# A change to a kernel

A Trainium2 kernel in raw Bass. Each change is traced through the code before it is run; then its result is given, and at the end why.

## The inputs

From the reference program:

~~~python
kernel_name = 'mk_audio_tower_d1_tok_audfeat512_r4_c4c472'
~~~

The reference program's inputs, by name, type and shape:

~~~text
x: float32 [32, 125, 23]
L0_tok_W: float32 [128, 115]
L0_tok_b: float32 [128]
L0_tok_gamma: float32 [128]
L0_tok_beta: float32 [128]
L0_attn_edge_index: int32 [2, 8192]
L0_attn_edge_attr: float32 [8192, 3]
L0_attn_q_w: float32 [128, 128]
L0_attn_q_b: float32 [128]
L0_attn_k_w: float32 [128, 128]
L0_attn_k_b: float32 [128]
L0_attn_v_w: float32 [128, 128]
L0_attn_v_b: float32 [128]
L0_attn_o_w: float32 [128, 128]
L0_attn_o_b: float32 [128]
L0_attn_eb_w: float32 [8, 3]
L0_attn_eb_b: float32 [8]
L0_ffn_Wr: float32 [128, 8]
L0_ffn_br: float32 [8]
L0_ffn_W1: float32 [8, 128, 512]
L0_ffn_b1: float32 [8, 512]
L0_ffn_W2: float32 [8, 512, 128]
L0_ffn_b2: float32 [8, 128]
~~~

## The kernel

This version passes the check below. Parts that the changes do not touch are left out, as marked.

~~~python
from contextlib import ExitStack
import numpy as np
import concourse.bass as bass
from concourse import mybir
F32 = mybir.dt.float32
BF16 = mybir.dt.bfloat16
I32 = mybir.dt.int32
ALU = mybir.AluOpType
ACT = mybir.ActivationFunctionType
AX = mybir.AxisListType
EPS = 1e-5
B, TF, DI = 32, 125, 23
CTX = 5
L = TF - CTX + 1
N = B * L
# ... lines 16 to 25 left out
NEDGE = 8192
EF = NEDGE // 128
EG = 8
E, F = 8, 512
FC = F // 128
NT = (N + E * 127) // 128
RING = 12
NOROW = 8192
CAP = 4352
EARLY = 5
WX = E + D + 1
ROW = 2 * D + 2
GROUPS = tuple((b, 4) for b in range(0, B, 4))
# ... lines 39 to 45 stand in the diff
        def sb(name, shape, dt=F32):
            return ctx.enter_context(nc.sbuf_tensor(name, shape, dt))
        def sem(name):
            return ctx.enter_context(nc.semaphore(name))
        region_d = nc.dram_tensor("region_d", [E * CAP, ROW], F32, kind="Internal").ap()
        psS = ctx.enter_context(nc.psum_tensor("psS", [128, 4, 512], F32))
        psO = ctx.enter_context(nc.psum_tensor("psO", [128, 512], F32))
        psU = ctx.enter_context(nc.psum_tensor("psU", [128, 512], F32))
        psB = ctx.enter_context(nc.psum_tensor("psB", [128, 2, 512], F32))
        banks = [psS[:, 0, :], psS[:, 1, :], psS[:, 2, :], psS[:, 3, :], psO[:, :], psU[:, :],
                 psB[:, 0, :], psB[:, 1, :]]
        ident = sb("ident", [128, 128])
        before = sb("before", [128, 128], BF16)
        ones_bf = sb("ones_bf", [128, 128], BF16)
        slot_iota = sb("slot_iota", [128, 128], BF16)
        rank8 = sb("rank8", [128, E])
        tile_iota = sb("tile_iota", [1, NT1])
        tile_rows = sb("tile_rows", [1, NT1])
        part_rows = sb("part_rows", [128, 1])
# ... lines 65 to 67 left out
        ones_e = sb("ones_e", [128, E])
# ... lines 69 to 145 left out
        seen = sb("seen", [128, NG + 1, E], BF16)
        picked_row = sb("picked_row", [128, 4, E])
        pos = sb("pos", [128, B], I32)
        early_n = sb("early_n", [128, E], I32)
        early_f = sb("early_f", [128, 2, E])
        early_to = sb("early_to", [128, E + 1])
        early_t = sb("early_t", [128, E + 1])
# ... lines 153 to 158 stand in the diff
        rest_t = sb("rest_t", [128, 2, E])
        base_e = sb("base_e", [128, E])
        lim = sb("lim", [128, 2, E])
        skip = sb("skip", [128, E])
        past = sb("past", [128, 3, E])
        slot = sb("slot", [128, 5])
        place = sb("place", [128, 3])
        eid = sb("eid", [1, NT], I32)
        row0 = sb("row0", [1, NT], I32)
        again = sb("again", [128, NT2], BF16)
        part0 = sb("part0", [128, 1])
        mask = sb("mask", [128, NT], I32)
        sidx = sb("sidx", [128, NT], I32)
# ... lines 172 to 178 left out
        l_x, l_tokW, l_proj, l_edges, l_cols, l_rows, l_ffn, l_attr, l_qkb, l_wr = map(
            sem, "l_x l_tokW l_proj l_edges l_cols l_rows l_ffn l_attr l_qkb l_wr".split())
        s_power, s_colio, s_seen = sem("s_power"), sem("s_colio"), sem("s_seen")
        a_keyT, a_1h, a_bits = sem("a_keyT"), sem("a_1h"), sem("a_bits")
        s_const, s_ident = sem("s_const"), sem("s_ident")
        s_rowset = sem("s_rowset")
        a_wt, a_w4, a_xt, a_y, a_bias = map(sem, "a_wt a_w4 a_xt a_y a_bias".split())
        a_wts, a_pat, a_relu, a_bst = map(sem, "a_wts a_pat a_relu a_bst".split())
        a_var, a_rstd, a_pool, a_ac = map(sem, "a_var a_rstd a_pool a_ac".split())
        a_chain, a_keyed, a_biasT, a_lasti, a_bpad, a_addk, a_vbm, a_vbo, a_ob, a_cen, a_wrc, a_owp, a_owx = map(
            sem, "a_chain a_keyed a_biasT a_lasti a_bpad a_addk a_vbm a_vbo a_ob a_cen a_wrc a_owp a_owx".split())
        s_S, s_nT, s_ST, s_PV, s_bT, s_OT, s_P = map(sem, "s_S s_nT s_ST s_PV s_bT s_OT s_P".split())
        s_h0, s_xn_T, s_k, s_q, s_V = map(sem, "s_h0 s_xn_T s_k s_q s_V".split())
        s_max, s_rd, s_on, s_qm, s_h1, s_sq2, s_x2 = map(sem, "s_max s_rd s_on s_qm s_h1 s_sq2 s_x2".split())
        s_kT, s_Vs, s_lg, s_sq1 = map(sem, "s_kT s_Vs s_lg s_sq1".split())
        s_exp, s_OTs, s_oT, s_h0T, s_h0k, s_xT, s_qs = map(sem, "s_exp s_OTs s_oT s_h0T s_h0k s_xT s_qs".split())
        s_v1, s_r1, s_xn, s_h0b, s_v2, s_r2 = map(sem, "s_v1 s_r1 s_xn s_h0b s_v2 s_r2".split())
        s_top = sem("s_top")
        r_oh, r_sum, r_seen, r_rank, r_pick, r_pos, r_cnt, r_chain, r_eid, r_row, r_again, r_mask, f_si = map(
# ... lines 198 to 203 stand in the diff
        f_Xt, f_xT, f_L1, f_hA, f_hV, f_L2, f_rs, f_y = map(
            sem, "f_Xt f_xT f_L1 f_hA f_hV f_L2 f_rs f_y".split())
        f_b1, f_b1T, f_w1 = sem("f_b1"), sem("f_b1T"), sem("f_w1")
        s_pause = sem("s_pause")
# ... lines 208 to 210 left out
        STEPS = B + 5
        def ranked(g):
            b0, nb = GROUPS[g]
            return b0 + nb + (5 if b0 + nb <= B - 8 else 6 if b0 + nb < B else 4)
        COUNT = ranked(EARLY - 1) + 1
        ALONG = STEPS - B
# ... lines 217 to 223 stand in the diff
            return psB[:, 1, 0:D] if s < 3 or s % 2 == 0 else psO[:, 0:D]
        def rank_bank(g):
            return psO[:, :] if g < NG - 2 else psB[:, 1, :] if g == NG - 2 else psU[:, :]
        def score_half(turned):
# ... lines 228 to 230 left out
        def _(sp):
            sp.dma_start(edge_i[:, :, :], edge_index.rearrange("a (f p) -> f a p", p=128)).then_inc(l_edges, 16)
            sp.dma_start(tokW_sb[:, :], tok_W).then_inc(l_tokW, 16)
            for n, w in enumerate((q_w, k_w, v_w, o_w)):
                sp.dma_start(proj_in[:, n, :], w).then_inc(l_proj, 16)
            sp.dma_start(Wr_sb[:, :], Wr).then_inc(l_wr, 16)
            for n, v in enumerate((tok_b, gamma, beta, v_b, o_b)):
                sp.dma_start(col3[:, n:n + 1], v.rearrange("(p a) -> p a", a=1)).then_inc(l_cols, 16)
            sp.wait_ge(s_rowset, 4)
# ... lines 240 to 242 left out
            for t, v in ((br_bc, br), (ebb_bc, eb_b)):
                sp.dma_start(t[:, :], v.partition_broadcast(128)).then_inc(l_rows, 16)
            sp.dma_start(ebw_bc[:, :], eb_w.rearrange("h k -> (h k)").partition_broadcast(128)).then_inc(l_rows, 16)
            sp.dma_start(b2_bc[:, :], b2.rearrange("e d -> (e d)").partition_broadcast(128)).then_inc(l_rows, 16)
            sp.wait_ge(l_attr, 16)
            sp.dma_start(W1_sb[:, :].rearrange("d (e f) -> d e f", e=E), W1.rearrange("e d f -> d e f")).then_inc(l_ffn, 16)
            sp.dma_start(W2_sb[:, :].rearrange("h (g o) -> h g o", o=D),
                         W2.rearrange("e (c h) o -> h (e c) o", h=128)).then_inc(l_ffn, 16)
            sp.dma_start(b1_in[:, :], b1.rearrange("e (c h) -> (e c) h", h=128)).then_inc(l_ffn, 16)
            sp.wait_ge(s_pads, 2)
            sp.dma_start(region_d[0:E * CAP, :].rearrange("(e r) c -> r e c", r=CAP)[0:128, :, :],
                         pads[:, :].unsqueeze(1).to_broadcast([128, E, ROW])).then_inc(d_pads, 16)
            def first_row(s):
                return sp.value_load(row0[0:1, s:s + 1], min_val=0, max_val=E * CAP - 128)
            def load_rows(s, first):
                u = s % RING
                if s >= RING:
                    sp.wait_ge(f_rs, s - RING + 1)
                sp.dma_start(xg[:, u, :], region_d[bass.ds(first, 128), :]).then_inc(f_ld[u], 16)
            sp.wait_ge(r_row, 1)
            first = first_row(0)
            sp.wait_ge(d_early, 16 * B1)
            sp.wait_ge(d_pads, 16)
            load_rows(0, first)
            for s in range(1, NT1):
# ... lines 268 to 276 stand in the diff
        @block.gpsimd
        def _(pool):
            pool.memset(ident[:, :], 0.0).then_inc(s_ident, 1)
            pool.wait_ge(s_ident, 1)
# ... lines 281 to 289 left out
            pool.memset(ones_bf[:, :], 1.0).then_inc(s_const, 1)
            pool.memset(ones_e[:, :], 1.0).then_inc(s_const, 1)
# ... lines 292 to 301 left out
            pool.iota(tile_iota[:, :], pattern=[[1, NT1]], base=0, channel_multiplier=0, **fl).then_inc(s_const, 1)
            pool.iota(tile_rows[:, :], pattern=[[128, NT1]], base=0, channel_multiplier=0, **fl).then_inc(s_const, 1)
# ... lines 304 to 314 left out
            pool.iota(col_iota[:, :], pattern=[[1, EF * EG]], base=1, channel_multiplier=0, **fl).then_inc(s_colio, 1)
            pool.iota(part0[:, :], pattern=[[0, 1]], base=0, channel_multiplier=1, **fl).then_inc(s_colio, 1)
            pool.iota(seen[:, :, :], pattern=[[0, NG + 1], [CAP, E]], base=0, channel_multiplier=0, **fl).then_inc(s_seen, 1)
            pool.wait_ge(s_seen, 1)
            pool.affine_select(out=seen[:, :, :], in_=seen[:, :, :], compare_op=ALU.is_ge, fill=0.0, base=-L,
                               pattern=[[0, NG + 1], [0, E]], channel_multiplier=1).then_inc(s_seen, 1)
            pool.iota(base_e[:, :], pattern=[[CAP, E]], base=0, channel_multiplier=0, **fl).then_inc(s_colio, 1)
# ... lines 322 to 328 stand in the diff
                      channel_multiplier=1).then_inc(s_rowid, 1)
            pool.wait_ge(a_var, 1)
            pool.tensor_scalar(bn_r[:, 0:1], bn_mv[:, 1:2], 1.0, EPS, ALU.mult, ALU.add).then_inc(a_pool, 1)
# ... lines 332 to 334 left out
            pool.indirect_dma_start(attr[0:L, :], None, edge_attr, bass.IndirectOffsetOnAxis(last_i[0:L, 0:1], 0),
                                    bounds_check=NEDGE - 1, oob_is_err=False).then_inc(l_attr, 16)
            def norm1(p):
                pool.wait_ge(s_sq1, 2 * p + 2)
                pool.tensor_scalar(var1[0:L, :], ss1[0:L, :], 1.0 / D, EPS, ALU.mult, ALU.add).then_inc(s_v1, 1)
# ... lines 340 to 346 left out
                pool.tensor_scalar(xn[0:L, 0, :], h0k[0:L, p % 2, 0, E:E + D], rs1[0:L, 0:1], 0.0, ALU.mult, ALU.add).then_inc(s_xn, 1)
                pool.tensor_scalar(xn[0:L, 1, :], h0k[0:L, p % 2, 1, E:E + D], rs1[0:L, 1:2], 0.0, ALU.mult, ALU.add).then_inc(s_xn, 1)
            def biased_rows(p):
                pool.wait_ge(a_ob, 1)
                pool.tensor_tensor(rows[0:L, 2 * p:2 * p + 2, 0:WX], h0k[0:L, p % 2, :, :],
                                   ob_bc[0:L, :].unsqueeze(1).to_broadcast([L, 2, WX]), ALU.add).then_inc(s_h0b, 1)
            def logits(g):
# ... lines 354 to 358 left out
                pool.tensor_tensor(lg[0:L, v:v + nb, :], rows[0:L, b0:b0 + nb, 0:E],
                                   rs2[0:L, v:v + nb].unsqueeze(2).to_broadcast([L, nb, E]), ALU.mult).then_inc(s_lg, 1)
                pool.wait_ge(s_lg, 2 * g + 1)
                pool.tensor_tensor(lg[0:L, v:v + nb, :], lg[0:L, v:v + nb, :],
                                   br_bc[0:L, :].unsqueeze(1).to_broadcast([L, nb, E]), ALU.add).then_inc(s_lg, 1)
            def rstd2(b):
                c = slice(b % 4, b % 4 + 1)
                pool.wait_ge(s_sq2, b + 1)
                pool.tensor_scalar(var2[0:L, c], ss2[0:L, c], 1.0 / D, EPS, ALU.mult, ALU.add).then_inc(s_v2, 1)
# ... lines 368 to 371 left out
                for g in range(NG):
                    if GROUPS[g][0] + GROUPS[g][1] == b + 1:
                        logits(g)
            def scatter_rows(b):
                g = next(n for n, (b0, nb) in enumerate(GROUPS) if b0 <= b < b0 + nb)
# ... lines 377 to 383 stand in the diff
                pool.wait_ge(f_y, s + 1)
                pool.indirect_dma_start(out, bass.IndirectOffsetOnAxis(sidx[:, s:s + 1], 0), y_out[:, u, :], None,
                                        bounds_check=N - 1, oob_is_err=False).then_inc(f_sca[u], 16)
            pauses = [0]
            def spare_clear():
                if pauses[0] > 0:
                    pool.wait_ge(s_pause, pauses[0])
                pool.memset(pause[:, :], 0.0).then_inc(s_pause, 1)
                pauses[0] += 1
# ... lines 393 to 397 left out
            done = 0
            for t in range(B):
                p = t // 2
                if t == 8:
# ... lines 402 to 414 stand in the diff
                    norm1(p + 2)
# ... lines 416 to 435 stand in the diff
                    pool.drain()
        @block.scalar
        def _(act):
# ... lines 439 to 493 left out
            tile_expert = [None, None]
            def expert_of(s):
                return act.value_load(eid[0:1, s:s + 1], min_val=0, max_val=E - 1)
            def W1_copy(s, e=None):
                if e is None:
                    e = expert_of(s)
                if s >= 2:
                    act.wait_ge(f_L1, s - 1)
                act.activation(W1_tile[:, s % 2, :], W1_sb[:, bass.ds(e * F, F)], ACT.Identity).then_inc(f_w1, 1)
                tile_expert[s % 2] = e
            def xgT_copy(s):
                act.wait_ge(f_Xt, s + 1)
                if s >= 2:
                    act.wait_ge(f_L1, s - 1)
                act.activation(xgT[:, s % 2, :], psB[:, 0, 0:128], ACT.Identity).then_inc(f_xT, 1)
            def relu(s):
                e = tile_expert[s % 2]
                act.wait_ge(f_L1, s + 1)
                if s >= 2:
                    act.wait_ge(f_L2, s - 1)
                for c in range(FC // 2):
                    ins = act.activation(hT[:, s % 2, c * 128:(c + 1) * 128], psS[:, s % 2, c * 128:(c + 1) * 128], ACT.Relu,
                                         bias=b1T[:, bass.ds(e * FC + c, 1)])
                ins.then_inc(f_hA, 1)
            def ffn_tile(s, end):
                if s + 1 < end:
                    W1_copy(s + 1)
                    xgT_copy(s + 1)
                relu(s)
# ... lines 523 to 554 left out
            for t in range(B):
# ... lines 556 to 562 left out
                if t == B - 1:
                    act.wait_ge(r_eid, 1)
# ... lines 565 to 582 left out
                if t == B - 3:
                    act.wait_ge(f_b1, 1)
                    act.activation(b1T[:, :], psB[:, 1, 0:E * FC], ACT.Identity).then_inc(f_b1T, 1)
# ... lines 586 to 591 left out
            xgT_copy(1)
            for t in range(B, STEPS):
                s = t - B
                if s > 0:
                    if has(t, 2):
                        sums_copy(t - 2)
                    if s >= 3:
                        W1_copy(s + 1)
                    xgT_copy(s + 1)
                relu(s)
                if has(t, 3):
                    turned_copy(t - 3)
                if s < 3:
# ... lines 605 to 617 stand in the diff
            links = [0]
            def link(ins, chain=a_chain, count=links):
                count[0] += 1
                ins.then_inc(chain, 1)
                dve.wait_ge(chain, count[0])
            dve.wait_ge(s_ident, 2)
            dve.tensor_scalar(idX[:, E:E + D], ident[:, :], -1.0 / D, None, ALU.add).then_inc(a_cen, 1)
            dve.wait_ge(l_edges, 16)
            link(dve.tensor_copy(edge_f[:, :, :], edge_i[:, :, :]))
            link(dve.tensor_scalar(edge_c[:, :, :], edge_f[:, :, :], 0.0, float(L - 1), ALU.max, ALU.min))
            link(dve.tensor_tensor(edge_c[:, :, :], edge_c[:, :, :], edge_f[:, :, :], ALU.is_equal))
            link(dve.tensor_tensor(edge_v[:, :], edge_c[:, 0, :], edge_c[:, 1, :], ALU.mult))
            dve.scalar_tensor_tensor(out=key[:, :], in0=edge_f[:, 1, :], scalar=1.0, in1=edge_v[:, :],
                                     op0=ALU.add, op1=ALU.mult).then_inc(a_keyed, 1)
# ... lines 632 to 652 left out
            dve.tensor_copy(vb_mat[:, :], col3[:, 3:4].to_broadcast([128, D])).then_inc(a_vbm, 1)
            dve.tensor_copy(ob_mat[:, :], col3[:, 4:5].to_broadcast([128, D])).then_inc(a_vbm, 1)
            bits = banks[2][0:L, 0:EF * EG]
            dve.wait_ge(a_bits, 8)
            dve.wait_ge(s_colio, 1)
# ... lines 658 to 663 left out
            dve.tensor_tensor(bn_ac[:, 1:2], col3[:, 2:3], bn_r[:, 0:1], ALU.subtract).then_inc(a_ac, 1)
# ... lines 665 to 673 left out
            dve.tensor_scalar(last_i[0:L, :], last[0:L, 0:1], -127.0 - 128 // EG, 0.0, ALU.add, ALU.max).then_inc(a_lasti, 1)
# ... lines 675 to 708 left out
            def expert_max(g):
# ... lines 710 to 712 left out
                dve.tensor_reduce(top[0:L, 0, 0:nb], lg[0:L, v:v + nb, :], AX.X, ALU.max).then_inc(s_top, 1)
                dve.wait_ge(s_top, 4 * g + 1)
                dve.tensor_tensor(eq[0:L, 0, 0:nb, :], lg[0:L, v:v + nb, :],
                                  top[0:L, 0, 0:nb].unsqueeze(2).to_broadcast([L, nb, E]), ALU.is_equal).then_inc(s_top, 1)
            def expert_rank(g):
                b0, nb = GROUPS[g]
                dve.wait_ge(s_top, 4 * g + 2)
                dve.tensor_tensor(eq[0:L, 1, 0:nb, :], eq[0:L, 0, 0:nb, :],
                                  rank8[0:L, :].unsqueeze(1).to_broadcast([L, nb, E]), ALU.mult).then_inc(s_top, 1)
                dve.wait_ge(s_top, 4 * g + 3)
                dve.tensor_reduce(top[0:L, 1, 0:nb], eq[0:L, 1, 0:nb, :], AX.X, ALU.max).then_inc(s_top, 1)
            def expert_onehot(g):
                b0, nb = GROUPS[g]
                dve.wait_ge(s_top, 4 * g + 4)
                dve.tensor_tensor(oh_bf[0:L, b0:b0 + nb, :], rank8[0:L, :].unsqueeze(1).to_broadcast([L, nb, E]),
                                  top[0:L, 1, 0:nb].unsqueeze(2).to_broadcast([L, nb, E]), ALU.is_equal).then_inc(r_oh, 1)
            def expert_seen(g):
                b0, nb = GROUPS[g]
                dve.wait_ge(r_oh, g + 1)
                with nc.allow_low_precision("whole numbers up to 32"):
                    dve.tensor_reduce(oh_sum[0:L, :], oh_bf[0:L, b0:b0 + nb, :].rearrange("p b e -> p e b"), AX.X,
                                      ALU.add).then_inc(r_sum, 1)
                dve.wait_ge(r_sum, g + 1)
                dve.tensor_tensor(seen[0:L, g + 1, :], seen[0:L, g, :], oh_sum[0:L, :], ALU.add).then_inc(r_seen, 1)
            def rows_picked(g):
                b0, nb = GROUPS[g]
                dve.wait_ge(r_rank, g + 1)
                dve.tensor_tensor(picked_row[0:L, 0:nb, :], rank_bank(g)[0:L, 384:384 + nb * E].rearrange("p (b e) -> p b e", e=E),
                                  oh_bf[0:L, b0:b0 + nb, :], ALU.mult).then_inc(r_pick, 1)
            def row_places(g):
                b0, nb = GROUPS[g]
                dve.wait_ge(r_pick, g + 1)
                with nc.allow_low_precision("whole numbers"):
                    dve.tensor_reduce(pos[0:L, b0:b0 + nb], picked_row[0:L, 0:nb, :], AX.X, ALU.add).then_inc(r_pos, 1)
            rl = [0]
            def rlink(ins):
                link(ins, r_chain, rl)
            def early_tiles():
                rlink(dve.tensor_scalar(early_n[:, :], early_n[:, :], 7, None, ALU.logical_shift_right))
                rlink(dve.tensor_copy(early_f[:, 0, :], early_n[:, :]))
                rlink(dve.tensor_tensor_scan(early_f[:, 1, :], ones_e[:, :], early_f[:, 0, :], 0.0, ALU.mult, ALU.add))
                rlink(dve.tensor_scalar(early_to[:, 1:E + 1], early_f[:, 1, :], float(NT1), None, ALU.min))
                rlink(dve.tensor_tensor(early_t[:, 0:E], early_to[:, 1:E + 1], early_to[:, 0:E], ALU.subtract))
            def early_experts():
                rlink(dve.tensor_scalar(early_skip[:, :], early_t[:, 0:E], -128.0, float(CAP), ALU.mult, ALU.add))
                rlink(dve.tensor_scalar(next_row[:, :], early_t[:, 1:E + 1], 128.0, float(CAP), ALU.mult, ALU.add))
                rlink(dve.scalar_tensor_tensor(out=slot_row[:, :], in0=early_t[:, 0:1], scalar=128.0, in1=part_rows[:, :],
                                               op0=ALU.mult, op1=ALU.add))
                rlink(dve.tensor_tensor(early_past[0:1, 0, :, :], early_to[0:1, 1:E + 1].unsqueeze(1).to_broadcast([1, NT1, E]),
                                        tile_iota[0:1, :].unsqueeze(2).to_broadcast([1, NT1, E]), ALU.is_le))
            def early_rows():
                with nc.allow_low_precision("whole numbers"):
                    dve.tensor_reduce(eid[0:1, 0:NT1], early_past[0:1, 0, :, :], AX.X, ALU.add).then_inc(r_eid, 1)
                rlink(dve.tensor_tensor(early_past[0:1, 1, :, :], early_past[0:1, 0, :, :],
# ... lines 767 to 772 stand in the diff
                    dve.wait_ge(f_sca[u], 16 * (s // RING))
                dve.wait_ge(f_L2, s + 1)
                dve.wait_ge(f_rs, s + 1)
                dve.tensor_tensor(y_out[:, u, :], tile_out(s), resid[:, u, :], ALU.add).then_inc(f_y, 1)
            def tile_expert(s):
                return dve.value_load(eid[0:1, s:s + 1], min_val=0, max_val=E - 1)
            def ffn_relu(s, e):
# ... lines 780 to 782 left out
                for c in range(FC // 2, FC):
                    ins = dve.tensor_scalar(hT[:, s % 2, c * 128:(c + 1) * 128], psS[:, 2 + s % 2, c % 2 * 128:(c % 2 + 1) * 128],
                                            b1T[:, bass.ds(e * FC + c, 1)], 0.0, ALU.add, ALU.max)
                ins.then_inc(f_hV, 1)
            def ffn_resid(s, e):
                u = s % RING
                dve.wait_ge(f_ld[u], 16 * (s // RING + 1))
                dve.tensor_tensor(sidx[:, s:s + 1], xg[:, u, ROW - 1:ROW].bitcast(I32), mask[:, s:s + 1], ALU.bitwise_or).then_inc(f_si, 1)
                dve.scalar_tensor_tensor(out=resid[:, u, :], in0=xg[:, u, 0:D], scalar=xg[:, u, D:D + 1],
                                         in1=b2_bc[:, bass.ds(e * D, D)], op0=ALU.add, op1=ALU.add).then_inc(f_rs, 1)
            def ffn_tile(s, begin):
                e = tile_expert(s)
                ffn_relu(s, e)
                ffn_resid(s, e)
                if s > begin:
                    finish_rows(s - 1)
# ... lines 799 to 803 left out
            def experts(g):
                expert_max(g)
                expert_rank(g)
                expert_onehot(g)
            def divided(b):
# ... lines 809 to 812 left out
                for a in range(2):
                    ins = dve.tensor_tensor(on[0:L, a * HG * HD:(a + 1) * HG * HD].rearrange("p (h c) -> p h c", c=HD),
# ... lines 815 to 817 left out
            def first_sublayer(b):
                dve.wait_ge(s_h0b, b // 2 + 1)
                dve.tensor_tensor(rows[0:L, b, 0:WX], psU[0:L, 121:121 + WX], rows[0:L, b, 0:WX], ALU.add).then_inc(s_h1, 1)
# ... lines 821 to 825 left out
                dve.scalar_tensor_tensor(out=sq2[0:L, b % 2, :], in0=rows[0:L, b, E:E + D], scalar=1.0, in1=rows[0:L, b, E:E + D],
                                         op0=ALU.mult, op1=ALU.mult, accum_out=ss2[0:L, b % 4:b % 4 + 1]).then_inc(s_sq2, 1)
            for t in range(B):
# ... lines 829 to 832 left out
                dve.tensor_reduce(nmax[0:L, :].rearrange("p (j c) -> p j c", c=HB)[:, :, HD + 1:HD + 3], score_half(0),
                                  AX.X, ALU.max, negate=True).then_inc(s_max, 1)
                for g in range(NG):
                    if ranked(g) == t:
                        dve.wait_ge(s_oT, t - 3)
                        rows_picked(g)
                if t == COUNT:
                    dve.wait_ge(r_cnt1, 1)
                    dve.wait_ge(s_oT, t - 3)
# ... lines 842 to 845 left out
                dve.tensor_tensor(qm[:, :, :], qT[:, p % 2, :, t % 2 * L:t % 2 * L + L],
                                  psU[:, 0:L].unsqueeze(1).to_broadcast([128, 2, L]), ALU.add).then_inc(s_qm, 1)
# ... lines 848 to 851 left out
                for g in range(NG):
                    if ranked(g) == t:
                        row_places(g)
                        expert_seen(g)
# ... lines 856 to 861 left out
                for g in range(NG):
                    if ranked(g) - 1 == t:
                        experts(g)
                if t == COUNT:
                    early_tiles()
                if t == COUNT + 1:
                    early_experts()
# ... lines 869 to 875 stand in the diff
                if has(t, 3):
                    dve.wait_ge(s_P, t - 3)
                    divided(t - 3)
                if t == B + 3:
                    dve.wait_ge(s_P, B)
                if has(t, 4):
                    first_sublayer(t - 4)
                if t == B:
                    experts(NG - 2)
# ... lines 885 to 902 stand in the diff
                counted = psU[:, 0:E]
                rlink(dve.tensor_scalar(all_t[:, :], counted, 127.0, None, ALU.add))
                dve.tensor_scalar(lim[:, 0, :], counted, -128.0, 0.0, ALU.add, ALU.max).then_inc(r_slots, 1)
# ... lines 906 to 912 stand in the diff
                rlink(dve.scalar_tensor_tensor(out=past[:, 0, :], in0=rest_t[:, 1, :], scalar=part0[:, 0:1], in1=ones_e[:, :],
                                               op0=ALU.is_le, op1=ALU.mult, accum_out=slot[:, 0:1]))
            def rest_rows():
                dve.wait_ge(r_slots, 3)
                dve.scalar_tensor_tensor(out=past[:, 1, :], in0=past[:, 0, :], scalar=1.0, in1=skip[:, :],
                                         op0=ALU.mult, op1=ALU.mult, accum_out=slot[:, 1:2]).then_inc(r_slots, 1)
# ... lines 919 to 949 stand in the diff
        def _(pe):
            def patches(t):
                if t == 5:
# ... lines 953 to 1067 left out
            def rank_rows(g):
                b0, nb = GROUPS[g]
                pe.wait_ge(r_oh, g + 1)
                if g > 0:
                    pe.wait_ge(r_seen, g)
                bank = rank_bank(g)
                to = bank[0:L, 384:384 + nb * E]
                pe.matmul(to, before[0:L, 0:L], oh_bf[0:L, b0:b0 + nb, :].rearrange("p b e -> p (b e)"), start=True, stop=False)
                for j in range(nb - 1):
                    pe.matmul(bank[0:L, 384 + (j + 1) * E:384 + nb * E], ones_bf[0:L, 0:L],
                              oh_bf[0:L, b0 + j, :].unsqueeze(1).to_broadcast([L, nb - 1 - j, E]), start=False, stop=False)
                pe.matmul(to, ones_bf[0:L + 1, 0:L], seen[0:L + 1, g, :].unsqueeze(1).to_broadcast([L + 1, nb, E]),
                          start=False, stop=True).then_inc(r_rank, 1)
            def transpose_rows(s):
                pe.wait_ge(f_ld[s % RING], 16 * (s // RING + 1))
                if s > 0:
                    pe.wait_ge(f_xT, s)
                pe.transpose(psB[:, 0, 0:128], xg[:, s % RING, D + 1:2 * D + 1], ident[:, :]).then_inc(f_Xt, 1)
            def tile_expert(s):
                return pe.value_load(eid[0:1, s:s + 1], min_val=0, max_val=E - 1)
            def ffn_second(s, e):
                pe.wait_ge(f_hA, s + 1)
                pe.wait_ge(f_hV, s + 1)
                if 0 < s < 3:
                    pe.wait_ge(f_y, s)
                elif s >= 3:
                    pe.wait_ge(f_y, s - 1)
                if s == 3:
                    pe.wait_ge(s_oT, B)
                for c in range(FC):
                    ins = pe.matmul(tile_out(s), hT[:, s % 2, c * 128:(c + 1) * 128],
                                    W2_sb[:, bass.ds(e * F + c * D, D)], start=(c == 0), stop=(c == FC - 1))
                ins.then_inc(f_L2, 1)
# ... lines 1101 to 1108 left out
                                    start=True, stop=True)
                ins.then_inc(f_L1, 1)
            def ffn_tile(s, end):
                pe.wait_ge(f_xT, s + 1)
# ... lines 1113 to 1121 stand in the diff
            pe.wait_ge(s_xT, 1)
            def turn(b):
                pe.wait_ge(s_on, b + 1)
                pe.transpose(psO[:, 256:256 + L], on[0:L, :], ident[0:L, 0:L]).then_inc(s_OT, 1)
            def turn_back(b):
                pe.wait_ge(s_OTs, b + 1)
                for a in range(2):
                    ins = pe.transpose(psU[0:L, 258 + a * 113:258 + a * 113 + 128], OTs[:, a, :], ident[:, :])
                ins.then_inc(s_bT, 1)
            def output(b):
                pe.wait_ge(s_oT, b + 1)
                pe.matmul(psU[0:L, 121:121 + WX], oT[:, :], owX[:, :], start=True, stop=True).then_inc(s_P, 1)
            def weigh(b):
                pe.wait_ge(s_exp, b + 1)
                pe.wait_ge(s_Vs, b // 2 + 1)
                if b >= 2:
                    pe.wait_ge(s_oT, b - 1)
# ... lines 1139 to 1143 left out
            for t in range(B):
# ... lines 1145 to 1156 left out
                if t == COUNT:
                    pe.wait_ge(r_seen, EARLY)
                    pe.wait_ge(s_OTs, t - 2)
                    pe.wait_ge(s_oT, t - 4)
                    pe.matmul(psO[:, 416:416 + E], ones_bf[0:L, :], seen[0:L, EARLY, :], start=True, stop=True).then_inc(r_cnt1, 1)
# ... lines 1162 to 1182 left out
                for g in range(NG):
                    if ranked(g) == t:
                        pe.wait_ge(s_oT, t - 3)
# ... lines 1186 to 1189 left out
                pe.transpose(psU[:, 0:L], nmax[0:L, :], ident[0:L, 0:L]).then_inc(s_nT, 1)
# ... lines 1191 to 1205 left out
                if t == B - 3:
                    pe.wait_ge(l_ffn, 48)
                    pe.wait_ge(s_xT, NP)
                    pe.transpose(psB[:, 1, 0:E * FC], b1_in[:, :], ident[0:E * FC, 0:E * FC]).then_inc(f_b1, 1)
# ... lines 1210 to 1231 left out
            for t in range(B + 1, STEPS):
                s = t - B
                e = tile_expert(s - 1)
                if has(t, 3):
                    pe.wait_ge(s_h1, t - 4)
                    pe.wait_ge(s_on, t - 3)
                    turn_back(t - 3)
                    output(t - 4)
                if has(t, 2):
# ... lines 1241 to 1246 stand in the diff
                    pe.wait_ge(s_h1, B - 1)
                    pe.wait_ge(s_on, B)
                    output(B - 1)
                ffn_first(s)
                if has(t, 3):
                    pe.wait_ge(s_OTs, min(t - 1, B))
# ... lines 1253 to 1283 stand in the diff
        'L0_attn_q_w', 'L0_attn_q_b', 'L0_attn_k_w', 'L0_attn_k_b', 'L0_attn_v_w', 'L0_attn_v_b', 'L0_attn_o_w',
        'L0_attn_o_b', 'L0_attn_eb_w', 'L0_attn_eb_b', 'L0_ffn_Wr', 'L0_ffn_br', 'L0_ffn_W1', 'L0_ffn_b1',
        'L0_ffn_W2', 'L0_ffn_b2']
def kernel(**inputs):
# ... lines 1288 to 1299 left out
~~~

## The check

Each version is built for the chip and then run in the instruction-level simulator with its race detector on. The run must end, and the outputs must be finite and agree with the reference within bounds. A version can fail by a data race, a semaphore race, a deadlock, NaN or inf, wrong values, a read of memory that it has not written, or a refusal by the build. The simulator fills memory that was never written with NaN and refuses most reads of bytes that still belong to an earlier tile.

## Change 1, to the kernel above

~~~diff
--- before.py
+++ after.py
@@ -39,7 +39,11 @@
 NG = len(GROUPS)
 B1 = GROUPS[EARLY - 1][0] + GROUPS[EARLY - 1][1]
 NT1 = (B1 * L - E * 127 + 127) // 128
-NT2 = NT - NT1
+MID = 7
+B2 = GROUPS[MID - 1][0] + GROUPS[MID - 1][1]
+NE = (B2 * L - E * 127 + 127) // 128
+NTM = NE - NT1
+NT2 = NT - NE
 def build(nc, x, tok_W, tok_b, gamma, beta, edge_index, edge_attr, q_w, q_b, k_w, k_b, v_w, v_b, o_w, o_b,
           eb_w, eb_b, Wr, br, W1, b1, W2, b2, out):
     with ExitStack() as ctx:
@@ -153,6 +157,14 @@
         early_skip = sb("early_skip", [128, E])
         next_row = sb("next_row", [128, E])
         slot_row = sb("slot_row", [128, 1])
+        mid_n = sb("mid_n", [128, E], I32)
+        mid_f = sb("mid_f", [128, 3, E])
+        mid_to = sb("mid_to", [128, E + 1])
+        taken = sb("taken", [128, E + 1])
+        mid_skip = sb("mid_skip", [128, E])
+        mid_past = sb("mid_past", [1, 2, NTM, E])
+        mid_at = sb("mid_at", [1, NTM])
+        rest_row = sb("rest_row", [128, 1])
         early_past = sb("early_past", [1, 2, NT1, E])
         early_at = sb("early_at", [1, NT1])
         all_t = sb("all_t", [128, E], I32)
@@ -198,6 +210,7 @@
             sem, "r_oh r_sum r_seen r_rank r_pick r_pos r_cnt r_chain r_eid r_row r_again r_mask f_si".split())
         d_early, d_rows, d_pads = sem("d_early"), sem("d_rows"), sem("d_pads")
         r_cnt1, r_slots = sem("r_cnt1"), sem("r_slots")
+        d_mid, r_cntm, r_took = sem("d_mid"), sem("r_cntm"), sem("r_took")
         s_pads, s_rowid = sem("s_pads"), sem("s_rowid")
         f_ld = [sem(f"f_ld{u}") for u in range(RING)]
         f_sca = [sem(f"f_sca{u}") for u in range(RING)]
@@ -217,7 +230,7 @@
         def scatter_step(b):
             g = next(n for n, (b0, nb) in enumerate(GROUPS) if b0 <= b < b0 + nb)
             first, i = ranked(g) + 1, b - GROUPS[g][0]
-            return first + (i if first < B - 2 else i // 2)
+            return first + i
         def has(t, back, n=B):
             return 0 <= t - back < n
         def tile_out(s):
@@ -268,9 +281,15 @@
                 load_rows(s, first_row(s))
             sp.wait_ge(r_row, 2)
             first = first_row(NT1)
-            sp.wait_ge(d_rows, 16 * (B - B1))
+            sp.wait_ge(d_mid, 16 * (B2 - B1))
             load_rows(NT1, first)
-            for s in range(NT1 + 1, NT):
+            for s in range(NT1 + 1, NE):
+                load_rows(s, first_row(s))
+            sp.wait_ge(r_row, 3)
+            first = first_row(NE)
+            sp.wait_ge(d_rows, 16 * (B - B2))
+            load_rows(NE, first)
+            for s in range(NE + 1, NT):
                 load_rows(s, first_row(s))
             for u in range(RING):
                 sp.wait_ge(f_sca[u], 16 * len(range(u, NT, RING)))
@@ -322,7 +341,9 @@
             pool.iota(part_rows[:, :], pattern=[[0, 1]], base=0, channel_multiplier=128, **fl).then_inc(s_colio, 1)
             pool.memset(early_to[:, 0:1], 0.0).then_inc(s_colio, 1)
             pool.memset(early_t[:, E:E + 1], 0.0).then_inc(s_colio, 1)
-            pool.memset(mask[:, 0:NT1], 0).then_inc(s_colio, 1)
+            pool.memset(mask[:, 0:NE], 0).then_inc(s_colio, 1)
+            pool.memset(mid_to[:, 0:1], 0.0).then_inc(s_colio, 1)
+            pool.memset(taken[:, E:E + 1], 0.0).then_inc(s_colio, 1)
             pool.memset(pads[:, 0:ROW - 1], 0.0).then_inc(s_pads, 1)
             pool.iota(pads[:, ROW - 1:ROW].bitcast(I32), pattern=[[0, 1]], base=NOROW, channel_multiplier=0).then_inc(s_pads, 1)
             pool.iota(rows[0:L, :, E + ROW - 1:E + ROW].bitcast(I32).rearrange("p b a -> p (b a)"), pattern=[[L, B]], base=0,
@@ -377,7 +398,7 @@
                 pool.wait_ge(r_pos, g + 1)
                 pool.wait_ge(s_x2, b + 1)
                 pool.indirect_dma_start(region_d, bass.IndirectOffsetOnAxis(pos[0:L, b:b + 1], 0), rows[0:L, b, E:E + ROW], None,
-                                        bounds_check=E * CAP - 1, oob_is_err=False).then_inc(d_early if b < B1 else d_rows, 16)
+                                        bounds_check=E * CAP - 1, oob_is_err=False).then_inc(d_early if b < B1 else d_mid if b < B2 else d_rows, 16)
             def scatter_out(s):
                 u = s % RING
                 pool.wait_ge(f_si, s + 1)
@@ -402,13 +423,7 @@
                     pool.wait_ge(d_pads, 16)
                 if t % 2 == 1 and t > 1 and p + 2 < NP:
                     biased_rows(p + 2)
-                if t == B - 2:
-                    for b in range(done, B - 8):
-                        if b > done:
-                            spare_clear()
-                        scatter_rows(b)
-                    done = B - 8
-                while t < B - 2 and done < B and scatter_step(done) <= t and done <= t - 8:
+                while done < B and scatter_step(done) <= t and done <= t - 8:
                     scatter_rows(done)
                     done += 1
                 if t % 2 == 0 and t > 0 and p + 2 < NP:
@@ -416,20 +431,21 @@
                 if has(t, 4):
                     rstd2(t - 4)
             for t in range(B, STEPS):
-                if t == B + 3:
-                    spare_clear()
-                    scatter_rows(B - 6)
+                if t < B + 2:
+                    scatter_rows(t - 10)
                 if has(t, 4):
                     rstd2(t - 4)
-                if t == B + 1:
-                    scatter_rows(B - 8)
-                if t == B + 2:
-                    scatter_rows(B - 7)
-            for b in range(B - 5, B):
-                if b > B - 5:
-                    spare_clear()
-                scatter_rows(b)
-            for s in range(NT):
+                if t == B + 1 or t == B + 2:
+                    scatter_rows(t - 9)
+            scatter_rows(B - 6)
+            spare_clear()
+            scatter_rows(B - 5)
+            for s in range(B - B2):
+                spare_clear()
+                scatter_out(s)
+                spare_clear()
+                scatter_rows(B2 + s)
+            for s in range(B - B2, NT):
                 spare_clear()
                 scatter_out(s)
                 if s == NT - 17:
@@ -605,13 +621,14 @@
                     W1_copy(s + 1)
                 if s > 0:
                     scaled_rows(t - 5)
-            for s in range(ALONG, NT1 - 1):
-                ffn_tile(s, NT1)
-            relu(NT1 - 1)
             act.wait_ge(r_eid, 2)
-            W1_copy(NT1)
-            xgT_copy(NT1)
-            for s in range(NT1, NT):
+            for s in range(ALONG, NE - 1):
+                ffn_tile(s, NE)
+            relu(NE - 1)
+            act.wait_ge(r_eid, 3)
+            W1_copy(NE)
+            xgT_copy(NE)
+            for s in range(NE, NT):
                 ffn_tile(s, NT)
         @block.vector
         def _(dve):
@@ -767,6 +784,30 @@
                                         early_skip[0:1, :].unsqueeze(1).to_broadcast([1, NT1, E]), ALU.mult))
                 rlink(dve.tensor_reduce(early_at[0:1, :], early_past[0:1, 1, :, :], AX.X, ALU.add))
                 dve.tensor_tensor(row0[0:1, 0:NT1], early_at[0:1, :], tile_rows[0:1, :], ALU.add).then_inc(r_row, 1)
+            def mid_tiles():
+                dve.wait_ge(r_took, 1)
+                rlink(dve.tensor_scalar(mid_n[:, :], mid_n[:, :], 7, None, ALU.logical_shift_right))
+                rlink(dve.tensor_tensor(mid_f[:, 0, :], mid_n[:, :], early_t[:, 0:E], ALU.subtract))
+                rlink(dve.tensor_tensor_scan(mid_f[:, 1, :], ones_e[:, :], mid_f[:, 0, :], 0.0, ALU.mult, ALU.add))
+                rlink(dve.tensor_scalar(mid_to[:, 1:E + 1], mid_f[:, 1, :], float(NTM), None, ALU.min))
+                rlink(dve.tensor_tensor(mid_f[:, 2, :], mid_to[:, 1:E + 1], mid_to[:, 0:E], ALU.subtract))
+                rlink(dve.tensor_tensor(taken[:, 0:E], early_t[:, 0:E], mid_f[:, 2, :], ALU.add))
+            def mid_experts():
+                rlink(dve.scalar_tensor_tensor(out=mid_skip[:, :], in0=taken[:, 0:E], scalar=-128.0, in1=next_row[:, :],
+                                               op0=ALU.mult, op1=ALU.add))
+                rlink(dve.tensor_scalar(next_row[:, :], taken[:, 1:E + 1], 128.0, float(CAP), ALU.mult, ALU.add))
+                rlink(dve.scalar_tensor_tensor(out=rest_row[:, :], in0=taken[:, 0:1], scalar=128.0, in1=part_rows[:, :],
+                                               op0=ALU.mult, op1=ALU.add))
+                rlink(dve.tensor_tensor(mid_past[0:1, 0, :, :], mid_to[0:1, 1:E + 1].unsqueeze(1).to_broadcast([1, NTM, E]),
+                                        tile_iota[0:1, 0:NTM].unsqueeze(2).to_broadcast([1, NTM, E]), ALU.is_le))
+            def mid_rows():
+                with nc.allow_low_precision("whole numbers"):
+                    dve.tensor_reduce(eid[0:1, NT1:NE], mid_past[0:1, 0, :, :], AX.X, ALU.add).then_inc(r_eid, 1)
+                rlink(dve.tensor_tensor(mid_past[0:1, 1, :, :], mid_past[0:1, 0, :, :],
+                                        mid_skip[0:1, :].unsqueeze(1).to_broadcast([1, NTM, E]), ALU.mult))
+                rlink(dve.tensor_reduce(mid_at[0:1, :], mid_past[0:1, 1, :, :], AX.X, ALU.add))
+                dve.scalar_tensor_tensor(out=row0[0:1, NT1:NE], in0=mid_at[0:1, :], scalar=slot_row[0:1, 0:1],
+                                         in1=tile_rows[0:1, 0:NTM], op0=ALU.add, op1=ALU.add).then_inc(r_row, 1)
             def finish_rows(s):
                 u = s % RING
                 if s >= RING:
@@ -869,7 +910,7 @@
             dve.wait_ge(l_ffn, 48)
             dve.wait_ge(f_b1T, 1)
             dve.wait_ge(r_eid, 1)
-            dve.wait_ge(s_colio, 7)
+            dve.wait_ge(s_colio, 9)
             e = tile_expert(0)
             for t in range(B, STEPS):
                 s = t - B
@@ -885,18 +926,20 @@
                     expert_seen(NG - 2)
                 if t == B + 1:
                     rows_picked(NG - 2)
+                    dve.wait_ge(r_cntm, 1)
+                    dve.tensor_copy(mid_n[:, :], psB[:, 1, 416:416 + E]).then_inc(r_took, 1)
                     row_places(NG - 2)
-                if t == B + 4:
-                    experts(NG - 1)
                 ffn_relu(s, e)
                 e_next = tile_expert(s + 1)
-                if t == B + 4:
-                    expert_seen(NG - 1)
-                    rows_picked(NG - 1)
-                    row_places(NG - 1)
                 ffn_resid(s, e)
                 if s > 0:
                     finish_rows(s - 1)
+                if t == B + 1:
+                    mid_tiles()
+                if t == B + 2:
+                    mid_experts()
+                if t == B + 3:
+                    mid_rows()
                 e = e_next
             def rest_tiles():
                 dve.wait_ge(r_cnt, 1)
@@ -906,7 +949,7 @@
                 rlink(dve.tensor_scalar(all_t[:, :], all_t[:, :], 7, None, ALU.logical_shift_right))
                 dve.wait_ge(r_slots, 1)
                 dve.tensor_tensor(lim[:, 1, :], lim[:, 0, :], base_e[:, :], ALU.add).then_inc(r_slots, 1)
-                rlink(dve.tensor_tensor(rest_t[:, 0, :], all_t[:, :], early_t[:, 0:E], ALU.subtract))
+                rlink(dve.tensor_tensor(rest_t[:, 0, :], all_t[:, :], taken[:, 0:E], ALU.subtract))
                 dve.scalar_tensor_tensor(out=skip[:, :], in0=all_t[:, :], scalar=-128.0, in1=next_row[:, :],
                                          op0=ALU.mult, op1=ALU.add).then_inc(r_slots, 1)
                 rlink(dve.tensor_tensor_scan(rest_t[:, 1, :], ones_e[:, :], rest_t[:, 0, :], 0.0, ALU.mult, ALU.add))
@@ -919,31 +962,38 @@
                 dve.scalar_tensor_tensor(out=past[:, 2, :], in0=expert_iota[:, :], scalar=slot[:, 0:1], in1=lim[:, 1, :],
                                          op0=ALU.is_equal, op1=ALU.mult, accum_out=slot[:, 2:3]).then_inc(r_slots, 1)
                 dve.wait_ge(r_slots, 4)
-                rlink(dve.tensor_tensor(slot[:, 3:4], slot[:, 1:2], slot_row[:, :], ALU.add))
+                rlink(dve.tensor_tensor(slot[:, 3:4], slot[:, 1:2], rest_row[:, :], ALU.add))
                 dve.tensor_scalar(place[:, 0:1], slot[:, 0:1], float(E - 1), None, ALU.min).then_inc(r_slots, 1)
                 dve.wait_ge(r_slots, 5)
                 rlink(dve.tensor_tensor(place[:, 1:2], slot[:, 3:4], slot[:, 2:3], ALU.min))
                 dve.wait_ge(r_slots, 6)
                 rlink(dve.tensor_tensor(place[:, 2:3], slot[:, 3:4], place[:, 1:2], ALU.subtract))
                 dve.tensor_scalar(again[0:NT2, :], ident[0:NT2, 0:NT2], place[0:NT2, 2:3], None, ALU.mult).then_inc(r_again, 1)
-            for s in range(ALONG, NT1):
-                if s == ALONG + 3:
+            dve.wait_ge(r_eid, 2)
+            for s in range(ALONG, NE):
+                if s == ALONG + 8:
                     dve.wait_ge(r_mask, 3)
-                    dve.tensor_copy(row0[0:1, NT1:NT], psU[0:1, 64:64 + NT2]).then_inc(r_row, 1)
-                    dve.tensor_copy(eid[0:1, NT1:NT], psU[0:1, 32:32 + NT2]).then_inc(r_eid, 1)
-                    rlink(dve.tensor_scalar(mask[:, NT1:NT], psU[:, 128:128 + NT2], part0[:, 0:1], float(NOROW), ALU.is_gt, ALU.mult))
+                    dve.tensor_copy(row0[0:1, NE:NT], psU[0:1, 64:64 + NT2]).then_inc(r_row, 1)
+                    dve.tensor_copy(eid[0:1, NE:NT], psU[0:1, 32:32 + NT2]).then_inc(r_eid, 1)
+                    rlink(dve.tensor_scalar(mask[:, NE:NT], psU[:, 128:128 + NT2], part0[:, 0:1], float(NOROW), ALU.is_gt, ALU.mult))
                 ffn_relu(s, e)
-                if s + 1 < NT1:
+                if s + 1 < NE:
                     e_next = tile_expert(s + 1)
                 ffn_resid(s, e)
                 e = e_next
                 finish_rows(s - 1)
                 if s == ALONG:
+                    experts(NG - 1)
+                    expert_seen(NG - 1)
+                if s == ALONG + 1:
+                    rows_picked(NG - 1)
+                    row_places(NG - 1)
+                if s == ALONG + 4:
                     rest_tiles()
-                if s == ALONG + 1:
+                if s == ALONG + 5:
                     rest_rows()
-            dve.wait_ge(r_eid, 2)
-            for s in range(NT1, NT):
+            dve.wait_ge(r_eid, 3)
+            for s in range(NE, NT):
                 ffn_tile(s, 0)
             finish_rows(NT - 1)
         @block.tensor
@@ -1113,9 +1163,9 @@
                 if s + 1 < end:
                     transpose_rows(s + 1)
                 ffn_first(s)
-                if s > NT1:
+                if s > NE:
                     ffn_second(s - 1, tile_expert(s - 1))
-            pe.wait_ge(s_colio, 7)
+            pe.wait_ge(s_colio, 9)
             pe.wait_ge(s_seen, 2)
             pe.wait_ge(a_addk, 1)
             pe.wait_ge(a_ob, 1)
@@ -1241,6 +1291,8 @@
                     weigh(t - 2)
                 if t == B + 1:
                     rank_rows(NG - 2)
+                    pe.wait_ge(r_seen, NG - 1)
+                    pe.matmul(psB[:, 1, 416:416 + E], ones_bf[0:L, :], seen[0:L, NG - 1, :], start=True, stop=True).then_inc(r_cntm, 1)
                 pe.wait_ge(f_xT, s + 1)
                 transpose_rows(s + 1)
                 if t == B + 3:
@@ -1253,31 +1305,33 @@
                     turn(t - 3)
                 if t == B + 1:
                     pe.wait_ge(r_pick, NG - 1)
+                    pe.wait_ge(r_took, 1)
                 ffn_second(s - 1, e)
             pe.wait_ge(s_h1, B)
-            pe.wait_ge(s_oT, B)
-            rank_rows(NG - 1)
-            for s in range(ALONG, NT1):
+            pe.wait_ge(r_eid, 2)
+            for s in range(ALONG, NE):
                 pe.wait_ge(f_xT, s + 1)
-                if s < NT1 - 1:
+                if s < NE - 1:
                     transpose_rows(s + 1)
                 ffn_first(s)
-                if s == ALONG:
+                ffn_second(s - 1, tile_expert(s - 1))
+                if s == ALONG + 1:
+                    rank_rows(NG - 1)
+                if s == ALONG + 3:
                     pe.wait_ge(r_seen, NG)
                     pe.wait_ge(r_pick, NG)
                     pe.matmul(psU[:, 0:E], ones_bf[0:L, :], seen[0:L, NG, :], start=True, stop=True).then_inc(r_cnt, 1)
-                if s == ALONG + 3:
+                if s == ALONG + 7:
                     pe.wait_ge(r_pos, NG)
                     pe.wait_ge(r_slots, 6)
                     pe.transpose(psU[0:1, 32:32 + NT2], place[0:NT2, 0:1], ident[0:NT2, 0:NT2]).then_inc(r_mask, 1)
                     pe.wait_ge(r_again, 1)
                     pe.transpose(psU[0:1, 64:64 + NT2], place[0:NT2, 1:2], ident[0:NT2, 0:NT2]).then_inc(r_mask, 1)
                     pe.matmul(psU[:, 128:128 + NT2], ones_bf[0:NT2, :], again[0:NT2, :], start=True, stop=True).then_inc(r_mask, 1)
-                ffn_second(s - 1, tile_expert(s - 1))
-            pe.wait_ge(r_eid, 2)
-            transpose_rows(NT1)
-            ffn_second(NT1 - 1, tile_expert(NT1 - 1))
-            for s in range(NT1, NT):
+            pe.wait_ge(r_eid, 3)
+            transpose_rows(NE)
+            ffn_second(NE - 1, tile_expert(NE - 1))
+            for s in range(NE, NT):
                 ffn_tile(s, NT)
             ffn_second(NT - 1, tile_expert(NT - 1))
 _INS = ['x', 'L0_tok_W', 'L0_tok_b', 'L0_tok_gamma', 'L0_tok_beta', 'L0_attn_edge_index', 'L0_attn_edge_attr',
~~~

### Trace

**1. The hunks, in order.**
- Constants: MID, B2, NE, NTM; NT2 redefined.
- SBUF: mid_n, mid_f, mid_to, taken, mid_skip, mid_past, mid_at, rest_row.
- Semaphores d_mid, r_cntm, r_took.
- scatter_step: one row block per step.
- SP: loads NT1..NE-1 after r_row 2 and d_mid, NE.. after r_row 3 and d_rows.
- Pool setup: wider mask memset, two new memsets on s_colio.
- scatter_rows: picks among three semaphores.
- Pool loops: scatters reordered, the last four interleaved with scatter_out.
- ACT: r_eid 2, then r_eid 3 at NE.
- DVE: mid_tiles, mid_experts, mid_rows; s_colio 9; a copy from psB bank 1 at t = B+1; group 7 moved to the later loop; the rest is built from taken and rest_row.
- PE: s_colio 9; a count matmul into psB[:, 1, 416:424]; r_took wait; rank_rows(7), the rest count and the transposes moved.

**2. Numbers.** L = 121, N = 3872, NT = 4888 // 128 = 38. B1 = 20 and NT1 = 1531 // 128 = 11. B2 = 28 and NE = 2499 // 128 = 19, so NTM = 8 and NT2 = 19. STEPS = 37, ALONG = 5, NG = 8. ranked gives 9, 13, 17, 21, 25, 29, 34, 36, and COUNT = 26.

**3. Does Pool scatter each batch once?** Group 5 (b = 20..23) has first = 30. At t = 30 batch 20 goes, at t = 31 batch 21; batch 22 has step 32, so done ends at 22. Then t = 32 gives 22; t = 33 gives 23 and `t - 9` = 24; t = 34 gives 25. After the loop come 26 and 27, then 28..31 between scatter_out(0..3). Each of the 32 appears once. d_mid reaches 16 × 8 and d_rows 16 × 4, the amounts SP waits for.

**4. Can Pool block itself?** At t = 33 it waits r_pos ≥ 7 for batch 24. That needs logits(6), reached at rstd2(27) at t = 31, earlier on Pool. At t = 34 batch 25 needs the same r_pos. logits(7) follows rstd2(31) at t = 35, behind no wait on group 7. scatter_rows(28) needs r_pos 8, from DVE at s = 6. finish_rows first waits on f_sca at s = 12, so DVE reaches s = 6 without Pool. No cycle shows.

**5. Are the tile addresses right?** mid_skip for expert k is CAP + 128·early[k+1] − 128·taken[k]. Summed over the e experts passed, plus slot_row[0] = 128·early[0] and 128·i, this gives e·CAP + 128·early[e] + 128·(i − mid tiles before e). That is the first untaken row. next_row is rewritten only after mid_skip, with rlink between. The rest then uses CAP + 128·taken[k+1] − 128·all[k], and rest_row supplies 128·taken[0]. The identity repeats. taken[:, E] is zeroed by the new memset, as is mid_to[:, 0]. The sum of floor(n/128) is at least 19 for 28 batches, and early took 11, so eight mid tiles exist.

**6. s_colio.** Increments: col_iota, part0, base_e, part_rows, early_to, early_t, mask, then the two new ones: nine. Both engines wait for 9. The memsets are ordered before DVE reads.

**7. PE at t = 33, s = 1.** The lines are
`rank_rows(NG - 2)`, `pe.wait_ge(r_seen, NG - 1)`, and the matmul into `psB[:, 1, 416:416 + E]`.
rank_bank(6) is psB[:, 1, :], so ranks lie in columns 384:416 and the count in 416:424. The bytes are disjoint, but both are in one 2 KiB bank.
DVE at t = 33 runs rows_picked(6): `dve.wait_ge(r_rank, g + 1)`, that is r_rank ≥ 7, then a tensor_tensor reading psB[0:121, 1, 384:416].

Is that read ordered before the count matmul? The only wait between the last rank matmul and the count is r_seen ≥ 7. expert_seen(6) stands directly after `experts(NG - 2)` under `if t == B`, so DVE raised r_seen to 7 in step 32, before rows_picked(6). The wait constrains seen[7], not the read. r_pick ≥ 7 is awaited only later, before ffn_second(0).

**8. Does the reverse order hold?** DVE waits for r_cntm only after rows_picked: `dve.wait_ge(r_cntm, 1)` precedes just the tensor_copy. So the rows_picked read and the count write have no path either way. When the last rank matmul completes it releases DVE, and the count matmul is next on PE with its wait already met. The count has 128 output rows and covers all four quadrants; DVE reads partitions 0..120, also all four.

The Trainium skill's PSUM page says a TensorE write and a VectorE access in the same bank and quadrant, even at different columns, collide, and that the hardware does not arbitrate; bank-wise guarding is its rule. This is such an unguarded pair.

**9. Compare the other two counts.** At COUNT = 26 the matmul into psO waits r_seen ≥ 5, and expert_seen(4) follows rows_picked(4) in DVE at t = 25; there r_seen does imply that the read has issued, and row_places waits r_pick. For group 7 the count into psU waits both r_seen 8 and `pe.wait_ge(r_pick, NG)`. For group 6, expert_seen comes first, in step 32, so r_seen stands for nothing about the read.

**10. The copy and ffn_second(0).** The copy of 416:424 waits r_cntm; ffn_second(0) writes psB[:, 1, 0:128] after r_pick 7 and r_took 1. Those two are closed. mid_n is int32 in SBUF, read after r_took 1.

**11. Group 7 and the rest.** DVE runs experts(7) at the end of s = 5, PE rank_rows(7) at s = 6 in psU, after s_h1 ≥ 32 freed it. DVE picks at the end of s = 6; PE counts at s = 8; DVE rest_tiles at s = 9 and rest_rows at s = 10; PE transposes at s = 12 after r_slots 6 and r_again; DVE copies at s = 13 after r_mask 3. The regions 32:51, 64:83 and 128:147 are disjoint. DVE issues r_row 3 and r_eid 3 there, and SP and ACT wait for them. No wait points backwards.

**12. eid and row0 readers.** Entries 11..18 are read by ACT, PE and DVE after r_eid 2, and by SP after r_row 2. Entries 19.. come after the third increments. The removed `pe.wait_ge(s_oT, B)` is still met by ffn_second at s = 3.

**13. Weighing.** Arithmetic, counts and progress hold. One fault stands: the count matmul into psB bank 1 is unordered with rows_picked(6) reading the same bank, and both become ready at the same event. Disjoint bytes leave some doubt whether the detector reports it. The forecast is a data race in the form of a PSUM bank conflict at t = B+1.

Verdict before the run: it fails with a data race (chance of passing: 27 in 100).

### Result

The version failed with a data race.

~~~text
PsumBankConflict: PSUM bank conflict (core 0): DVE READ(psB) and the earlier PE WRITE(psB) both use PSUM bank 7, partitions 0-31, and nothing orders them: the earlier instruction is PE instruction #1249 and engine DVE is only synchronized with PE instructions through #1248.
Prior Instruction I-7887 :  PE Matmult wait:S[r_seen]>=7 out=[dt.float32@psB_set+928:[[1024, 128], [1, 8]]] in=[dt.bfloat16@seen_set+56:[[72, 121], [1, 8]], dt.bfloat16@ones_bf_set:[[128, 121], [1, 128]]] start_tensor_calc=True stop_tensor_calc=True tile_size=(128, 128) tile_position=(0, 0)  update:S[r_cntm]++1
Current Instruction I-4409 : DVE TensorTensor wait:S[r_rank]>=7 out=[dt.float32@picked_row_set:[[32, 121], [1, 32]]] in=[dt.float32@psB_set+896:[[1024, 121], [1, 32]], dt.bfloat16@oh_bf_set+192:[[256, 121], [1, 32]]] op=AluOpType.mult  update:S[r_pick]++1
~~~

## Trying a fix

Steps 7 and 8 found this fault. PE #1249, updating r_cntm, is the count matmul at psB+928; the DVE read at psB+896 is rows_picked(6), known to follow only #1248, the last rank matmul. The count needs r_pick at 7, beside r_seen.

~~~diff
--- before.py
+++ after.py
@@ -1293,4 +1293,5 @@
                     rank_rows(NG - 2)
                     pe.wait_ge(r_seen, NG - 1)
+                    pe.wait_ge(r_pick, NG - 1)
                     pe.matmul(psB[:, 1, 416:416 + E], ones_bf[0:L, :], seen[0:L, NG - 1, :], start=True, stop=True).then_inc(r_cntm, 1)
                 pe.wait_ge(f_xT, s + 1)
~~~

The seventh r_pick increment comes when rows_picked(6) completes, so the count can no longer write bank 7 under that read. DVE reaches rows_picked(6) with r_rank at 7, which PE has already issued, and waits for r_cntm only afterwards, so no cycle is seen. The copy to mid_n is closed by r_took before ffn_second(0). The main risk is a second fault in the moved group 7 or mid tile code that this conflict hid. Chance of passing: 84 in 100.

The patched version passed the check.

The run confirms that the count ordered behind `rows_picked(6)` passes, with no second fault behind the conflict; the patched version was not run on a chip. The patch cures the fault. It gives up the overlap of DVE's read with the count and with the `transpose_rows(2)` and `ffn_first(1)` behind it on PE. The later `pe.wait_ge(r_pick, NG - 1)` before `ffn_second` is now redundant. Moving DVE's `dve.wait_ge(r_cntm, 1)` ahead of `rows_picked(NG - 2)` would also order the pair, with the count first.

## Why change 1 failed

The deciding rule is in the Trainium skill's PSUM page and in the check: a TensorE write and a VectorE read of one bank and quadrant need an order between them, disjoint columns included. In the kernel before the change no count went into this bank; `r_rank` put the read after the rank matmuls, and `r_pick` held back `ffn_second`. By that page a chip is exposed when the two overlap: `PSUM_COLLISION` is raised, and the reader mostly gets wrong data.

The trace in hindsight. Steps 7 and 8 decided it, and step 9 rightly showed why the other two counts are ordered.

Step 4's "DVE reaches s = 6 without Pool" is too broad: `experts(NG - 1)` at s = 5 works on the `lg` rows that `logits(7)` writes on Pool. That work stands before `scatter_rows(28)` in Pool's order, so the step's finding of no cycle stands.

Step 11 is inexact: "PE transposes at s = 12 after r_slots 6 and r_again" holds for the second transpose and the matmul; the first waits for `r_pos` 8 and `r_slots` 6, before `r_again`.

Step 13's doubt that "disjoint bytes" might go unreported is settled: the message names bank 7 and partitions 0-31, although the two accesses use disjoint columns.

To carry over. When a matmul is added that writes a PSUM bank and quadrant that another engine still reads, check that its wait is raised after that read, or that the read waits for it; disjoint columns of the bank do not help, and a semaphore raised before the read does not order it.
